# A change to a kernel

A Trainium2 kernel in raw Bass. Each change is traced through the code before it is run; then its result is given, and at the end why.

## The inputs

From the reference program:

~~~python
kernel_name = 'mk_flamingo_gated_d1_seqx_r4_a84ed0'
~~~

The reference program's inputs, by name, type and shape:

~~~text
x: float32 [1, 2048, 256]
ctx_768: float32 [1, 1601, 192]
g_xattn: float32 [1]
g_ffn: float32 [1]
L0_xattn_Wq: float32 [256, 256]
L0_xattn_bq: float32 [256]
L0_xattn_Wk: float32 [192, 256]
L0_xattn_bk: float32 [256]
L0_xattn_Wv: float32 [192, 256]
L0_xattn_bv: float32 [256]
L0_xattn_W1: float32 [256, 512]
L0_xattn_b1: float32 [512]
L0_xattn_W2: float32 [512, 256]
L0_xattn_b2: float32 [256]
L0_ffn_Wg: float32 [256, 16]
L0_ffn_bg: float32 [16]
L0_ffn_w1: float32 [16, 256, 256]
L0_ffn_b1: float32 [16, 1]
L0_ffn_w2: float32 [16, 256, 256]
L0_ffn_b2: float32 [16, 1]
L0_ffn_w3: float32 [16, 256, 256]
L0_ffn_b3: float32 [16, 1]
~~~

## The kernel

This version passes the check below. Parts that the changes do not touch are left out, as marked.

~~~python
import concourse.bass as bass
from concourse import mybir
from contextlib import ExitStack
F32, BF16, U32, I32 = mybir.dt.float32, mybir.dt.bfloat16, mybir.dt.uint32, mybir.dt.int32
ALU, ACT, AX = mybir.AluOpType, mybir.ActivationFunctionType, mybir.AxisListType
T, D, C, S = 2048, 256, 192, 1601
H, DH = 16, 16
FF = 2 * D
EX, TOP = 16, 64
EPS = 1e-5
SCALE = 1.0 / DH ** 0.5
QB = 512
NB = T // QB
HG = 4
NG = H // HG
STEPS = NB * NG
QT = QB // 128
KT = -(-S // 128)
KLAST = S - (KT - 1) * 128
TILES = HG * KT
RING = 3
# ... lines 22 to 24 left out
REST = S - WIDE * 512
# ... lines 26 to 29 left out
PARTS = 3 * DH * 2
LATE_LOADS = 9
HM = 8
CH = C // 2
K_WORDS, Q_WORDS, V_WORDS = HG * S // 2, HG * QB // 2, KT * HG * (DH + 1)
GROUP_WORDS = K_WORDS + Q_WORDS + V_WORDS
EXPERT_WORDS = 2 * D
FIT = [0, 0, 2 * GROUP_WORDS // EXPERT_WORDS, 3 * GROUP_WORDS // EXPERT_WORDS, 3 * EX]
PROJ = ([("k", 0, c, n) for c, n in CHUNKS] + [("k", 1, *CHUNKS[0]), ("q", 0, 0, QB)]
        + [("k", 1, c, n) for c, n in CHUNKS[1:]] + [("q", 1, 0, QB)] + [("q", m, b * QB, QB) for b in range(1, NB) for m in (0, 1)])
NPROJ = len(PROJ)
ON_GPSIMD = [4] + list(range(6, NPROJ))
# ... lines 42 to 49 stand in the diff
TC = 256
NC = (T - QB) // TC
LAST0 = EX * TOP
def offsets():
    p = list(range(128))
    return ([TC * (i % NC) for i in p], [TOP * NC * i for i in p],
            [i % 2 * TOP * EX // 2 + i // 2 - (LAST0 - TOP) for i in p],
            *([T - QB + t * 128 + i for i in p] for t in range(QT)))
# ... lines 58 to 62 left out
def plan(n):
    units = []
    if n >= NG:
        units += MLP_UNITS if n % NG == 0 else LN_UNITS if n % NG == 1 else []
    if n < STEPS - 1:
        units = units + [(NEG_AT, "neg")]
    return sorted(units, key=lambda u: u[0])
def spare_bank_order():
# ... lines 71 to 80 stand in the diff
def ring_bank(j, per_step):
    return 1 if j == per_step - 1 else j % RING
def ring_wait(j, per_step):
    bank = ring_bank(j, per_step)
    before = [k for k in range(j) if ring_bank(k, per_step) == bank]
    if before:
        return before[-1] + 1
    return max(k for k in range(per_step) if ring_bank(k, per_step) == bank) + 1 - per_step
class Step:
    def __init__(self, n0, r=None):
        self.n0, self.r, self.g = n0, r, n0 % NG
    def after(self, k):
        return Step(self.n0 + k, self.r)
# ... lines 94 to 102 stand in the diff
    def halves(self, scale):
        const = self.n0 // 2 * scale
        return const if self.r is None else self.r * (NG // 2 * scale) + const
def wait(eng, sem, value):
    if not isinstance(value, int) or value > 0:
        eng.wait_ge(sem, value)
def run_steps(eng, step):
    for n in range(STEPS):
        step(Step(n))
def row_max_chunks(n0):
    out = []
    for q in range(QT):
        ahead, t = 1 + (q + LEAD) // QT, (q + LEAD) % QT
        if n0 + ahead < STEPS:
            out += [(ahead, t, h, c) for h, c in TILE_CHUNK_KEYS]
    return out
def flamingo(nc, const, x, ctx_t, wq, b_qk, wk, wv, bv, w1, b1, w2, b2, wg, bg, gates, ew, eb, out):
    es = ExitStack()
    with es:
        def sb(name, shape, dt):
            return es.enter_context(nc.sbuf_tensor(name, shape, dt))
        def pb(name, shape, dt):
            return es.enter_context(nc.psum_tensor(name, shape, dt))
        def sem(name):
            return es.enter_context(nc.semaphore(name))
        def dram(name, shape, dt):
            return nc.dram_tensor(name, shape, dt, kind="Internal").ap()
        region = sb("region", [128, 3 * EX * 2 * D], F32)
        k_rows, q_rows, v_cols = [], [], []
        for g in range(NG):
            at = g * GROUP_WORDS
# ... lines 134 to 145 left out
        att_t = xn_t[:, 4 * QB:6 * QB].rearrange("p (k n) -> p k n", k=2)
        xn2_t = xn_t[:, 6 * QB:8 * QB].rearrange("p (k n) -> p k n", k=2)
        ctx_sb = sb("ctx_sb", [128, 2, S], F32)
        logits = ctx_sb[0:EX, :, :].rearrange("p k s -> p (k s)")[:, 0:T]
# ... lines 150 to 157 left out
        wg_sb = sb("wg_sb", [128, 2, EX], F32)
        bg_sb = sb("bg_sb", [EX, 1], F32)
        eb_sb = sb("eb_sb", [128, 3, EX // 2], F32)
        gate_in = sb("gate_in", [128, 2], F32)
        gate = sb("gate", [128, 2], F32)
        eps = sb("eps", [128, 1], F32)
        ident = sb("ident", [128, 128], F32)
        spread = sb("spread", [128, 2, 128], F32)
# ... lines 166 to 171 stand in the diff
        xn2_id = sb("xn2_id", [128, QT * (D + 1)], F32)
        xn2_rows = xn2_id[:, :].rearrange("p (t d) -> p t d", t=QT)
        xn2 = xn2_rows[:, :, 0:D]
        last_id = xn2_id[:, :].bitcast(U32).rearrange("p (t d) -> p t d", t=QT)[:, :, D]
        att_raw = sb("att_raw", [128, 2, QB], F32)
        den = sb("den", [128, H * QB // 128], F32)
        den_inv = sb("den_inv", [128, H * QB // 128], F32)
        rden = sb("rden", [128, QB], F32)
        pv_raw = sb("pv_raw", [128, 2, QB], F32)
# ... lines 181 to 185 left out
        split_own = sb("split_own", [128, 2, 7 * QB // 2], F32)
        def three_parts(buf):
            return buf.bitcast(BF16).rearrange("p (j n) -> p j n", j=3)
        SPLIT = [(buf[:, 0:QB], buf[:, QB:2 * QB], three_parts(buf[:, 2 * QB:7 * QB // 2]))
                 for buf in (p_flat[:, 0:4 * QB], p_flat[:, 4 * QB:8 * QB], split_own[:, 0, :], split_own[:, 1, :])]
        x2_flat, pv_flat = (b[:, :, :].rearrange("p a n -> p (a n)") for b in (x2, pv_raw))
        SPLIT += [(att_raw[:, 0, :], att_raw[:, 1, :], three_parts(pv_flat[:, 0:3 * QB // 2])),
                  (x2_flat[:, 0:QB], x2_flat[:, QB:2 * QB], three_parts(cand_space[:, 0:3 * QB // 2]))]
        q_scr = [dram(f"q_scr{m}", [3, 128, T], BF16) for m in range(2)]
        k_scr = [dram(f"k_scr{m}", [3, 128, S], BF16) for m in range(2)]
        xn2_scr = dram("xn2_scr", [T - QB, D], F32)
        logit_scr = dram("logit_scr", [EX, T - QB], F32)
        cand_scr = dram("cand_scr", [EX * NC, TOP], F32)
# ... lines 199 to 210 stand in the diff
        b2_scaled, x_biased = sem("b2_scaled"), sem("x_biased")
        ln_stat, ln_mean, ln_std, ln_rstd, ln_out = (
            sem("ln_stat"), sem("ln_mean"), sem("ln_std"), sem("ln_rstd"), sem("ln_out"))
        xt_filled, xt_free = sem("xt_filled"), sem("xt_free")
        proj_filled, proj_free, part1_ready = sem("proj_filled"), sem("proj_free"), sem("part1_ready")
        part2_ready = sem("part2_ready")
        split_v, split_g = sem("split_v"), sem("split_g")
        stored = [sem(f"stored{c}") for c in range(NPROJ)]
        k_relaid = [sem(f"k_relaid{g}") for g in range(NG)]
        q_loaded = [sem(f"q_loaded{g}") for g in range(NG)]
        a_filled, a_free, neg_ready = sem("a_filled"), sem("a_free"), sem("neg_ready")
        spare_filled, spare_free = sem("spare_filled"), sem("spare_free")
        neg_split, neg_rows = sem("neg_split"), sem("neg_rows")
        scores_ready, exp_done, pv_done, pv_out = (
            sem("scores_ready"), sem("exp_done"), sem("pv_done"), sem("pv_out"))
# ... lines 226 to 231 stand in the diff
        cand_pos = cand_space[0:EX * NC, TC + TOP:TC + 2 * TOP].bitcast(U32)
        cand_id = cand_space[0:EX * NC, TC + 2 * TOP:TC + 3 * TOP].bitcast(U32)
        cand_e = cand_space[0:EX, TC + 3 * TOP:TC + (3 + NC) * TOP]
        finalists = sb("finalists", [EX, TOP + QB], F32)
        early_pos = sb("early_pos", [EX, TOP], U32)
        top_v = sb("top_v", [EX, TOP], F32)
        top_pos = sb("top_pos", [EX, TOP], U32)
        place = sb("place", [EX, TOP], F32)
        place_tmp = sb("place_tmp", [EX, 2, TOP], F32)
        weight = sb("weight", [EX, TOP], F32)
# ... lines 242 to 247 left out
        token_odd = sb("token_odd", [TOP, PAIRS], U32)
        zeros = sb("zeros", [128, D], F32)
        tok_flat = split_own[:, :, :].rearrange("p a n -> p (a n)")[:, 0:PAIRS * (D + 1)]
# ... lines 251 to 253 left out
        early_ids = sem("early_ids")
# ... lines 255 to 257 left out
        w_in = [sem(f"w_in{l}") for l in range(3)]
        chunk_in, cand_ready, cand_stored, cand_id_stored, cand_e_in = (
            sem("chunk_in"), sem("cand_ready"), sem("cand_stored"), sem("cand_id_stored"), sem("cand_e_in"))
        early_step, early_stored, top_step = sem("early_step"), sem("early_stored"), sem("top_step")
        place_ready, slots_filled, place_in = sem("place_ready"), sem("slots_filled"), sem("place_in")
        sum_ready, weight_ready, weight_in = sem("sum_ready"), sem("weight_ready"), sem("weight_in")
        negtop_ready, top_exp, last_logits = sem("negtop_ready"), sem("top_exp"), sem("last_logits")
        token_in = [sem(f"token_in{a}") for a in range(EX // 2)]
        token_f_ready, odd_filled, odd_ready = sem("token_f_ready"), sem("odd_filled"), sem("odd_ready")
        zeros_ready, odd_zero = sem("zeros_ready"), sem("odd_zero")
        x_gathered = [sem(f"x_gathered{a}") for a in range(EX // 2)]
        t_filled, t_free, l_filled = sem("t_filled"), sem("t_free"), sem("l_filled")
        relu_done, y_ready = sem("relu_done"), sem("y_ready")
        scattered = [sem(f"scattered{h}") for h in range(2)]
        merged = sem("merged")
# ... lines 273 to 279 left out
        block = es.enter_context(nc.Block())
        def part(c, j, n):
            return SPLIT[c % SPLIT_BUFS][2][:, 2 - j if PROJ[c][0] == "k" else j, 0:n]
        NEG_DMAS, ATT_DMAS = 3 * 16, HG * 16
# ... lines 284 to 292 left out
        def _(sp):
# ... lines 294 to 315 left out
            def load_mlp():
# ... lines 317 to 322 left out
                sp.dma_start(wg_sb[:, :, :], wg.rearrange("(k p) o -> p k o", k=2)).then_inc(mlp_in, 16)
                sp.dma_start(bg_sb[:, :], bg).then_inc(mlp_in, 16)
# ... lines 325 to 333 left out
            def relay_k(g):
                m, h0 = g * HG // HM, g * HG % HM
                for c in range(NPROJ):
                    if PROJ[c][:2] == ("k", m):
                        sp.wait_ge(stored[c], 16)
                for row, parts in ((0, 3), (3, 2), (5, 1)):
                    src = k_scr[m][3 - parts:3, :, :].rearrange("j (d h) n -> (j d) h n", h=HM)
                    sp.dma_start(k_rows[g][row * DH:(row + parts) * DH, :, :],
                                 src[:, h0:h0 + HG, :]).then_inc(k_relaid[g], 16)
            def load_q(s):
                m, h0 = s.g * HG // HM, s.g * HG % HM
                for row, parts in ((0, 3), (3, 2), (5, 1)):
                    src = q_scr[m][0:parts, :, :].rearrange("j (d h) n -> (j d) h n", h=HM)
                    sp.dma_start(q_rows[s.g][row * DH:(row + parts) * DH, :, :],
                                 src[:, h0:h0 + HG, bass.ds(s.block(scale=QB), QB)]).then_inc(q_loaded[s.g], 16)
            def put_neg(s):
                for j in range(3):
                    sp.wait_ge(neg_split, s.count(3, j + 1))
                    sp.dma_start(q_rows[s.g][PARTS + j:PARTS + j + 1, :, :].rearrange("p h n -> p (h n)"),
                                 neg_parts[:, j, :]).then_inc(neg_rows, 16)
# ... lines 354 to 366 stand in the diff
                sp.dma_start(rden[0:H, :], den_inv[:, :]).then_inc(rden_ready, 16)
            def store_x2(b):
                wait(sp, spare_free, b.use("w2_1") + 1)
                sp.dma_start(out[bass.ds(b.block(scale=QB), QB), :].rearrange("(t p) d -> p t d", p=128),
                             x2[:, :, :]).then_inc(x2_free, 16)
            def store_xn2(b):
                wait(sp, ln_out, b.block(1, QT) + NB * QT)
                place, rows = ((row_table[LAST0:LAST0 + QB, :], xn2_rows) if b.n0 == STEPS - 1 else
                               (xn2_scr[bass.ds(b.block(scale=QB), QB), :], xn2))
                sp.dma_start(place.rearrange("(t p) d -> p t d", p=128), rows).then_inc(xn2_free, 16)
            def store_logits(b):
                wait(sp, spare_free, b.use("lg") + 1)
                sp.dma_start(logit_scr[:, bass.ds(b.block(scale=QB), QB)],
                             logits[:, bass.ds(b.block(scale=QB), QB)]).then_inc(logit_stored, 16)
# ... lines 381 to 411 left out
            def step(s):
                if s.n0 >= 1:
                    move_attention(s.after(-1))
                if s.n0 == STEPS - 2:
                    sp.wait_ge(logit_stored, 16 * (NB - 1))
# ... lines 417 to 419 left out
                if s.n0 == 1:
                    for c in range(9, NPROJ):
                        sp.wait_ge(stored[c], 16)
                prev = Step(s.n0 - NG, s.r)
                if s.n0 > NG and s.g == 1:
                    store_x2(prev)
                if s.n0 + 2 < STEPS:
# ... lines 427 to 433 stand in the diff
                if s.n0 + 1 < STEPS:
                    put_neg(s.after(1))
            run_steps(sp, step)
            last = Step(STEPS - 1)
            sp.wait_ge(cand_ready, 25)
            sp.dma_start(cand_scr, cand).then_inc(cand_stored, 16)
            sp.dma_start(cand_id_scr.rearrange("(p n) o -> p (n o)", n=TOP), cand_id).then_inc(cand_id_stored, 16)
            sp.wait_ge(cand_stored, 16)
            sp.dma_start(cand_e, cand_scr.rearrange("(e c) n -> e (c n)", e=EX)).then_inc(cand_e_in, 16)
            move_attention(last)
            move_inverses(last)
# ... lines 445 to 450 left out
            store_xn2(last)
            store_x2(last)
        @block.gpsimd
        def _(pool):
            for i, c in enumerate(ON_GPSIMD):
                n = PROJ[c][3]
                full, rest, _ = SPLIT[c % SPLIT_BUFS]
                pool.wait_ge(part1_ready, c + 1)
                pool.tensor_tensor(out=rest[:, 0:n], in0=full[:, 0:n], in1=part(c, 0, n),
                                   op=ALU.subtract).then_inc(split_g, 1)
# ... lines 461 to 472 stand in the diff
                        pool.wait_ge(token_in[a], count)
                    pool.indirect_dma_start(into(a), None, table, bass.IndirectOffsetOnAxis(index[:, a:a + 1], 0),
                                            bounds_check=rows - 1).then_inc(sems[a], 16)
            def id_of(a):
                return token_slot[:, a:a + 1]
# ... lines 478 to 483 left out
            gather(range(PAIRS), id_of, token_in, cand_id_scr, place_slot, EX * NC * TOP, 0)
            pool.wait_ge(xn2_free, 16 * (NB - 1) + 1)
            gather(range(PAIRS), row_of, x_gathered, xn2_scr, token_slot, T - QB, 16)
            pool.tensor_copy(tok_id, token_slot[:, :]).then_inc(early_ids, 1)
            pool.wait_ge(early_stored, 16)
            pool.wait_ge(xn2_free, 16 * NB + 1)
# ... lines 490 to 492 left out
            pool.wait_ge(x2_free, 16 * NB + 1)
# ... lines 494 to 508 left out
            pool.dma_start(out.rearrange("(p t) d -> p (t d)", p=256), odd_sum.rearrange("(p t) d -> p (t d)", p=256),
                           accum_op=ALU.add, max_dma_last_dim=8 * D * 4).then_inc(merged, 16)
            pool.wait_ge(merged, 16)
        @block.scalar
        def _(act):
            act.wait_ge(eps_ready, 1)
            def block_std(b):
                act.wait_ge(ln_mean, QT * (b + 1))
                tiles = slice(b * QT, (b + 1) * QT)
                act.activation(std[:, tiles], moments[:, tiles, 1], ACT.Sqrt, bias=eps[:, :]).then_inc(ln_std, 1)
            def transposed_x(b):
                for k in range(2):
                    act.wait_ge(xt_filled, 2 * b + k + 1)
                    act.activation(xn_tv[:, k, b * QB:(b + 1) * QB], (ps_m if k == 0 else ps_v)[:, :],
                                   ACT.Copy).then_inc(xt_free, 1)
            def projected(c):
# ... lines 525 to 527 left out
                act.wait_ge(proj_filled, fill + 1)
                if c >= SPLIT_BUFS:
                    act.wait_ge(stored[c - SPLIT_BUFS], 16)
                act.activation(full[:, 0:n], ps_s[:, fill % RING, 0:n], ACT.Identity,
                               bias=bqk[:, 0 if kind == "q" else 1, m:m + 1]).then_inc(proj_free, 1)
# ... lines 533 to 538 left out
            def values(v):
                keys = 128 if v < KT - 1 else KLAST
                fill = FILLS.index(("v", v))
                act.wait_ge(proj_filled, fill + 1)
                if v == 0:
                    act.wait_ge(v_ones, NG)
                for g in range(NG):
                    cols = slice(g * HG * DH, (g + 1) * HG * DH)
                    last = act.activation(v_cols[g][0:keys, v, :, 0:DH],
                                          ps_s[0:keys, fill % RING, cols].rearrange("p (h d) -> p h d", h=HG),
                                          ACT.Copy)
                last.then_inc(proj_free, 1)
# ... lines 551 to 573 left out
            for c in range(NPROJ - SPLIT_BUFS, NPROJ):
# ... lines 575 to 577 left out
            def unit(s, name):
                b = Step(s.n0 - NG, s.r)
                ps_m = bank(s, name)
                if name.startswith("w1_"):
                    m = int(name[3])
                    wait(act, spare_filled, b.use(name) + 1)
                    act.activation(hidden[:, m, :], ps_m[:, :], ACT.Relu,
                                   bias=b1_sb[:, m:m + 1]).then_inc(spare_free, 1)
                elif name.startswith("tr"):
                    wait(act, spare_filled, b.use(name) + 1)
                    act.activation(xn2_t[:, int(name[2]), :], ps_m[:, :], ACT.Copy).then_inc(spare_free, 1)
# ... lines 589 to 598 stand in the diff
            def pv_copy(s):
                wait(act, pv_done, s.count(KT, KT))
                if s.n0 >= 2:
                    wait(act, att_moved[s.g % 2], s.halves(ATT_DMAS))
                    wait(act, den_moved[s.g % 2], s.halves(16))
                act.activation(pv_raw[:, s.g % 2, :], ps_v[:, :], ACT.Copy).then_inc(pv_out, 1)
            def step(s):
                units = dict()
                for kt, name in plan(s.n0):
                    units.setdefault(kt, []).append(name)
                for kt in range(KT):
                    keys = 128 if kt < KT - 1 else KLAST
                    for h in range(HG):
                        j = HG * kt + h
                        wait(act, scores_ready, s.count(TILES, j + 1))
                        if h == 0 and s.n0 * KT + kt >= 2:
                            wait(act, pv_done, s.count(KT, kt - 1))
                        act.activation(probs[0:keys, (s.g * KT + kt) % 2, h, :], score_bank(s, j)[0:keys, :], ACT.Exp,
# ... lines 617 to 631 stand in the diff
                unit(past, name)
            act.wait_ge(negtop_ready, 1)
            act.wait_ge(spare_free, len(ORDER))
            act.activation(xn_t[0:EX, 0:T], logits[:, :], ACT.Exp, bias=neg_top,
                           accum_out=exp_sum).then_inc(sum_ready, 1)
            act.wait_ge(place_ready, 2)
            act.activation(weight[:, :], top_v[:, :], ACT.Exp, bias=neg_top).then_inc(top_exp, 1)
            for a, l in RELUS:
                act.wait_ge(l_filled, ITEMS.index((a, l)) + 1)
                act.activation(h_out[:, a, :], ps_l[a % 3][:, 0:D], ACT.Relu,
                               bias=eb_sb[:, l, a:a + 1]).then_inc(relu_done, 1)
# ... lines 643 to 648 stand in the diff
                    dve.bn_stats(stats[:, t0 + t, :], src[:, t, :]).then_inc(ln_stat, 1)
                aggregate(base, t0)
            def aggregate(base, t0=0):
                wait(dve, ln_stat, base + QT)
                if not isinstance(base, int):
                    dve.memset(carrier[:, 0:1], 0.0)
                for t in range(QT):
# ... lines 656 to 662 stand in the diff
                    dve.tensor_scalar(xn2[:, t, :], src[:, t, :], moments[:, t0 + t, 0:1], rstd[:, t0 + t:t0 + t + 1],
                                      ALU.subtract, ALU.mult).then_inc(ln_out, 1)
            def split(c):
                n, i = PROJ[c][3], ON_VECTOR.index(c)
                full, rest, _ = SPLIT[c % SPLIT_BUFS]
                dve.wait_ge(part1_ready, c + 1)
                dve.tensor_tensor(out=rest[:, 0:n], in0=full[:, 0:n], in1=part(c, 0, n),
                                  op=ALU.subtract).then_inc(split_v, 1)
# ... lines 671 to 673 left out
                dve.tensor_tensor(out=part(c, 2, n), in0=rest[:, 0:n], in1=part(c, 1, n),
                                  op=ALU.subtract).then_inc(split_v, 1)
# ... lines 676 to 678 left out
            def x_normal(b):
                if b:
                    dve.wait_ge(xt_filled, 2 * b)
                dve.wait_ge(ln_mean, QT * (b + 1))
                normalise(x_in[:, b * QT:(b + 1) * QT, :], b, QT * b)
            dve.memset(carrier[:, 1:2], 0.0).then_inc(x2_free, 1)
            dve.memset(carrier[:, 2:3], 0.0).then_inc(xn2_free, 1)
            dve.memset(rden[:, :], 0.0).then_inc(rden_zero, 1)
            for g in range(NG):
                dve.memset(v_cols[g][:, :, :, DH:DH + 1], 1.0).then_inc(v_ones, 1)
# ... lines 689 to 707 left out
            def neg_max(s):
                wait(dve, a_free, s.count(ACH, ACH))
                if s.n0 >= 2:
                    wait(dve, spare_filled, Step(s.n0 - 2, s.r).use("neg") + 1)
# ... lines 712 to 714 left out
            def neg_to_parts(s, j):
                if j == 0:
                    wait(dve, spare_filled, s.use("neg") + 1)
                    if s.n0 >= 1:
                        wait(dve, neg_rows, s.count(NEG_DMAS))
                    dve.tensor_copy(neg_parts[:, 0, :], ps_m[0:HG * QT, 0:128]).then_inc(neg_split, 1)
                if j == 1:
                    wait(dve, neg_split, s.count(3, 1))
                    dve.tensor_tensor(out=neg_rest[:, :], in0=ps_m[0:HG * QT, 0:128], in1=neg_parts[:, 0, :],
                                      op=ALU.subtract).then_inc(spare_free, 1)
                if j == 2:
                    wait(dve, spare_free, s.use("neg") + 1)
                    dve.tensor_copy(neg_parts[:, 1, :], neg_rest[:, :]).then_inc(neg_split, 1)
                if j == 3:
                    wait(dve, neg_split, s.count(3, 2))
                    dve.tensor_tensor(out=neg_parts[:, 2, :], in0=neg_rest[:, :], in1=neg_parts[:, 1, :],
                                      op=ALU.subtract).then_inc(neg_split, 1)
            def unit(s, name):
                b = Step(s.n0 - NG, s.r)
                ps_m = bank(s, name)
                if name.startswith("bc"):
                    k = int(name[2])
                    if k == 0:
                        for parity in range(2):
                            wait(dve, att_moved[parity], b.block(1, NG // 2 * ATT_DMAS))
                    wait(dve, spare_filled, b.use(name) + 1)
                    dve.tensor_tensor(out=att_t[:, k, :], in0=ps_m[:, :], in1=att_raw[:, k, :],
                                      op=ALU.mult).then_inc(spare_free, 1)
                elif name.startswith("w2_"):
# ... lines 744 to 749 stand in the diff
                    dve.scalar_tensor_tensor(out=x2[:, tiles, :], in0=ps_m.rearrange("p (t d) -> p t d", t=2),
                                             scalar=gate[:, 0:1],
                                             in1=x_in[:, bass.ds(b.block(scale=QT) + 2 * half, 2), :],
                                             op0=ALU.mult, op1=ALU.add).then_inc(spare_free, 1)
# ... lines 754 to 759 stand in the diff
                if half == 0:
                    wait(dve, ln_out, b.block(0, QT) + NB * QT)
                    wait(dve, ln_mean, b.block(0, QT) + NB * QT)
                for t in (2 * half, 2 * half + 1):
                    dve.bn_stats(stats[:, t, :], x2[:, t, :]).then_inc(ln_stat, 1)
                if half:
                    aggregate(b.block(0, QT) + NB * QT)
            def router_norm(b, half):
                if half == 0:
                    wait(dve, xn2_free, b.block(scale=16) + 1)
                    wait(dve, ln_mean, b.block(1, QT) + NB * QT)
                normalise(x2[:, :, :], b.block() + NB, tiles=range(2 * half, 2 * half + 2))
            def between(s, kt):
                prev = Step(s.n0 - NG, s.r)
                if s.n0 >= NG and s.g == 0 and kt == 2:
                    denominators(prev)
                if s.n0 > NG and s.g == 1:
# ... lines 777 to 784 stand in the diff
            def step(s):
                chunks = row_max_chunks(s.n0)
                neg_from = FIRST_CHUNK[NEG_AT] + HG
                for kt in range(KT):
                    first, after = (min(c, len(chunks)) for c in FIRST_CHUNK[kt:kt + 2])
                    for i in range(first, after):
                        if i == first + HG:
                            between(s, kt)
# ... lines 793 to 798 left out
                    if after - first <= HG:
                        between(s, kt)
                    if kt == NEG_AT and s.n0 == STEPS - 2:
# ... lines 802 to 816 left out
            dve.tensor_scalar(b2_sb[:, :], b2_sb[:, :], gate[:, 0:1], None, ALU.mult).then_inc(b2_scaled, 1)
            dve.tensor_copy(last_id, off[:, 3:3 + QT])
            run_steps(dve, step)
            def top_rounds(values, places, src, done):
                for k in range(TOP // 8):
# ... lines 822 to 826 left out
                    if k == 0 and done is top_step:
                        dve.tensor_scalar(neg_top, top_v[:, 0:1], -1.0, None, ALU.mult).then_inc(negtop_ready, 1)
# ... lines 829 to 831 left out
                dve.wait_ge(done, 3 * TOP // 8)
            dve.wait_ge(chunk_in, 16)
            top_rounds(cand, cand_pos, chunk_logits, cand_ready)
            dve.tensor_scalar(cand_id, cand_pos, off[0:EX * NC, 0:1], None, ALU.add).then_inc(cand_ready, 1)
            dve.wait_ge(cand_e_in, 16)
            top_rounds(finalists[:, 0:TOP], early_pos, cand_e, early_step)
            dve.tensor_scalar(place[:, :], early_pos[:, :], off[0:EX, 1:2], None, ALU.add).then_inc(place_ready, 1)
            dve.wait_ge(slots_filled, 1)
# ... lines 840 to 846 stand in the diff
            for half in range(2):
                router_norm(last, half)
            dve.wait_ge(last_logits, 1)
            top_rounds(top_v, top_pos, finalists[:, :], top_step)
            dve.tensor_scalar(place_tmp[:, 0, :], top_pos[:, :], float(EX // 2 - 1), off[0:EX, 2:3],
                              ALU.mult, ALU.add).then_inc(top_step, 1)
            dve.wait_ge(top_step, 25)
            dve.scalar_tensor_tensor(out=place_tmp[:, 1, :], in0=top_pos[:, :], scalar=float(TOP),
                                     in1=place_tmp[:, 0, :], op0=ALU.is_lt, op1=ALU.mult).then_inc(top_step, 1)
            dve.wait_ge(top_step, 26)
            dve.scalar_tensor_tensor(out=place[:, :], in0=top_pos[:, :], scalar=float(LAST0 - TOP),
                                     in1=place_tmp[:, 1, :], op0=ALU.add, op1=ALU.add).then_inc(place_ready, 1)
# ... lines 859 to 878 left out
            for i, (a, l) in enumerate(ITEMS):
# ... lines 880 to 887 left out
                if l == 2:
                    if a == GROUPS[g][0]:
                        dve.wait_ge(odd_filled, g + 1)
                        dve.tensor_copy(token_odd[:, cols], ps_m[0:TOP, cols]).then_inc(odd_ready, 1)
# ... lines 892 to 894 left out
                    dve.tensor_scalar(y_out[:, a, :], ps_l[a % 3][:, 0:D], eb_sb[:, 2, a:a + 1],
                                      weight_slot[:, a:a + 1], ALU.add, ALU.mult).then_inc(y_ready, 1)
        @block.tensor
        def _(pe):
# ... lines 899 to 901 left out
            def project(c, k):
# ... lines 903 to 908 left out
                if k == 0 and kind == "q":
                    pe.wait_ge(q_in, 16)
                    pe.wait_ge(xt_free, 2 * (c0 // QB) + 2)
                last = pe.matmul(ps_s[:, fill % RING, 0:n], w[0:rows, k, m * 128:(m + 1) * 128],
                                 src[0:rows, k, c0:c0 + n], start=k == 0, stop=k == 1)
                if k:
                    last.then_inc(proj_filled, 1)
            def transpose_x(b, k):
                pe.wait_ge(ln_out, QT * (b + 1))
                if b:
                    pe.wait_ge(xt_free, 2 * b + k - 1)
                for t in range(QT):
                    last = pe.transpose((ps_m if k == 0 else ps_v)[:, t * 128:(t + 1) * 128],
                                        xn2[:, t, k * 128:(k + 1) * 128], ident[:, :])
                last.then_inc(xt_filled, 1)
            def values(v, k):
# ... lines 925 to 930 left out
                last = pe.matmul(ps_s[0:keys, fill % RING, 0:D], ctx_sb[0:rows, k, v * 128:v * 128 + keys],
                                 wv_sb[0:rows, k, :], start=k == 0, stop=k == 1)
                if k:
                    last.then_inc(proj_filled, 1)
            def row_max(s, t, h, c):
                g_local = t * QCHUNKS + TILE_CHUNK_KEYS.index((h, c))
                if g_local == 0:
                    wait(pe, q_loaded[s.g], s.block(1, 3 * 16))
# ... lines 939 to 944 left out
                if h < HG:
                    last = pe.matmul(bank, q_rows[s.g][0:PARTS, h, cols],
                                     k_rows[s.g][0:PARTS, h, c * 512:(c + 1) * 512], start=True, stop=True)
                else:
                    for each in range(HG):
                        last = pe.matmul(bank[:, each * REST:(each + 1) * REST], q_rows[s.g][0:PARTS, each, cols],
                                         k_rows[s.g][0:PARTS, each, WIDE * 512:S], start=True, stop=True)
                last.then_inc(a_filled, 1)
            def transpose_neg(s):
                wait(pe, neg_ready, s.count(1, 1))
                if s.n0:
                    wait(pe, spare_free, s.use("neg"))
                else:
                    pe.wait_ge(xt_free, 2 * NB)
                pe.transpose(ps_m[0:HG * QT, 0:128], negmax[:, s.g % 2, :], ident[:, :]).then_inc(spare_filled, 1)
            def unit(s, name):
                b = Step(s.n0 - NG, s.r)
                ps_m = bank(s, name)
                if name == "neg":
                    return transpose_neg(s.after(1))
                wait(pe, spare_free, b.use(name if s.n0 < STEPS else first_of(name)))
                if name.startswith("bc"):
                    if name == "bc0":
                        wait(pe, rden_ready, b.block(1, 16))
# ... lines 969 to 974 stand in the diff
                elif name.startswith("w2_"):
                    for t in range(2):
                        rows = slice((2 * int(name[3]) + t) * 128, (2 * int(name[3]) + t + 1) * 128)
                        for k in range(4):
                            last = pe.matmul(ps_m[:, t * D:(t + 1) * D], hidden[:, k, rows], w2_sb[:, k, :],
                                             start=k == 0, stop=k == 3)
                elif name.startswith("tr"):
                    k = int(name[2])
                    wait(pe, ln_out, b.block(1, QT) + NB * QT)
                    for t in range(QT):
                        last = pe.transpose(ps_m[:, t * 128:(t + 1) * 128], xn2[:, t, k * 128:(k + 1) * 128],
# ... lines 986 to 992 stand in the diff
                wait(pe, exp_done, s.count(TILES, HG * (kt + 1)))
                if kt == 0 and s.n0:
                    wait(pe, pv_out, s.count(1))
                for h in range(HG):
                    last = pe.matmul(ps_v[32 * h:32 * h + DH + 1, :], v_cols[s.g][0:keys, kt, h, :],
                                     probs[0:keys, (s.g * KT + kt) % 2, h, :], start=kt == 0, stop=kt == KT - 1)
                last.then_inc(pv_done, 1)
            def step(s):
                chunks = row_max_chunks(s.n0)
                todo = iter(chunks)
                def next_chunks(count):
                    for _, (ahead, t, h, c) in zip(range(count), todo):
                        row_max(s.after(ahead), t, h, c)
                for kt in range(KT):
                    keys = 128 if kt < KT - 1 else KLAST
                    for h in range(HG):
                        j = HG * kt + h
                        if s.n0 == STEPS - 1 and RING <= j < 2 * RING:
                            wait(pe, a_free, s.count(ACH, ACH))
                        elif s.n0 * TILES + j >= RING:
                            read = j - 2 * RING + 1 if s.n0 == STEPS - 1 and j >= RING else ring_wait(j, TILES)
# ... lines 1014 to 1031 left out
            for what, i, *k in PROLOGUE:
# ... lines 1033 to 1038 left out
                else:
                    q, h, c = i
                    row_max(Step(q // QT), q % QT, h, c)
                    if i == (QT, 0, 2):
                        transpose_neg(Step(0))
            pe.wait_ge(proj_free, NPROJ + KT)
            pe.wait_ge(ones_in, 16 * NG)
            pe.wait_ge(mlp_in, 16 * LATE_LOADS)
            run_steps(pe, step)
            last, past = Step(STEPS - 1), Step(STEPS)
            times_v(last, KT - 1)
            def to_slots(src, col):
                pairs = ident[0:EX, 0:EX].rearrange("p (a h) -> p h a", h=2)
                for h in range(2):
                    last = pe.matmul(slots[h * TOP:(h + 1) * TOP, col:col + EX // 2], src[:, :], pairs[:, h, :],
                                     start=True, stop=True)
                last.then_inc(slots_filled, 1)
            stay_awake(4)
# ... lines 1057 to 1063 stand in the diff
                unit(past, name)
            pe.wait_ge(spare_free, len(ORDER))
            pe.wait_ge(top_step, 15)
            stay_awake(10)
            pe.wait_ge(place_ready, 2)
            to_slots(place, 0)
# ... lines 1070 to 1072 left out
            def transpose_rows(i):
# ... lines 1074 to 1084 left out
                for k in range(2):
                    last = pe.transpose(ps_t[a % 3][:, k * 128:(k + 1) * 128], src[:, k * 128:(k + 1) * 128],
                                        ident[:, :])
                last.then_inc(t_filled, 1)
            transpose_rows(0)
            for i, (a, l) in enumerate(ITEMS):
# ... lines 1091 to 1100 left out
                for k in range(2):
                    for h in range(2):
                        last = pe.matmul(ps_l[a % 3][h * TOP:(h + 1) * TOP, 0:D], h_in[:, a, k, h * TOP:(h + 1) * TOP],
                                         w_exp[:, l, 2 * a + h, k, :], start=k == 0, stop=k == 1)
                last.then_inc(l_filled, 1)
# ... lines 1106 to 1110 left out
def prologue_order():
    def halves(what, i):
        return [(what, i, 0), (what, i, 1)]
    order = sum((halves("proj", c) for c in range(4)), []) + halves("xt", 0) + halves("proj", 4) + halves("proj", 5)
# ... lines 1115 to 1127 left out
def prologue_order_dve():
    order = [u for u in PROLOGUE if u[0] == "max" or u[0] == "xt" and u[1] and not u[2]]
    for b in range(1, NB):
        at = order.index(("xt", b, 0))
        order.insert(max(0, at - 8), order.pop(at))
    return order
PROLOGUE = prologue_order()
# ... lines 1135 to 1185 left out
~~~

## The check

Each version is built for the chip and then run in the instruction-level simulator with its race detector on. The run must end, and the outputs must be finite and agree with the reference within bounds. A version can fail by a data race, a semaphore race, a deadlock, NaN or inf, wrong values, a read of memory that it has not written, or a refusal by the build. The simulator fills memory that was never written with NaN and refuses most reads of bytes that still belong to an earlier tile.

## Change 1, to the kernel above

~~~diff
--- before.py
+++ after.py
@@ -42,8 +42,9 @@
 ON_VECTOR = [c for c in range(NPROJ) if c not in ON_GPSIMD]
 SPLIT_BUFS = 6
 SPREAD = 0.85
-MLP_UNITS = [(4, "bc0"), (5, "bc1"), (6, "w1_0"), (7, "w1_1"), (8, "w1_2"), (9, "w1_3"), (11, "w2_0"), (12, "w2_1")]
-LN_UNITS = [(5, "tr0"), (6, "tr1"), (8, "lg")]
+BC_UNITS = [(0, "bc0"), (0, "bc1")]
+MLP_UNITS = [(6, "w1_0"), (7, "w1_1"), (8, "w1_2"), (9, "w1_3"), (11, "w2_0"), (12, "w2_1")]
+LN_UNITS = [(6, "tr0"), (7, "tr1"), (9, "lg")]
 NEG_AT = 10
 TILE_CHUNKS = [ACH // KT] * KT
 FIRST_CHUNK = [sum(TILE_CHUNKS[:kt]) for kt in range(KT + 1)]
@@ -71,10 +72,9 @@
     order = [("neg", 0)]
     for n in range(STEPS):
         order += [("neg", n + 1) if u == "neg" else (u, n // NG - 1) for _, u in plan(n)]
-    order += [(u, NB - 1) for _, u in MLP_UNITS + LN_UNITS]
+    order += [(u, NB - 1) for _, u in BC_UNITS + MLP_UNITS + LN_UNITS]
     return {key: k for k, key in enumerate(order)}
 ORDER = spare_bank_order()
-USES_PER_BLOCK = NG + len(MLP_UNITS) + len(LN_UNITS)
 def expert_dmas(layer):
     cuts = sorted({4 * k for k in range(3 * EX // 4)} | {f for f in FIT if f < 3 * EX})
     return sum(layer * EX <= c < (layer + 1) * EX for c in cuts)
@@ -94,9 +94,8 @@
     def count(self, per_step, plus=0):
         const = per_step * self.n0 + plus
         return const if self.r is None else self.r * (per_step * NG) + const
-    def use(self, unit):
-        k = ORDER[(unit, self.n0 if unit == "neg" else self.n0 // NG)]
-        return k if self.r is None else self.r * USES_PER_BLOCK + k
+    def use(self, unit, block=None):
+        return ORDER[(unit, self.n0 if unit == "neg" else self.n0 // NG if block is None else block)]
     def block(self, plus=0, scale=1):
         const = (self.n0 // NG + plus) * scale
         return const if self.r is None else self.r * scale + const
@@ -166,6 +165,7 @@
         stats = sb("stats", [128, T // 128, 6], F32)
         moments = sb("moments", [128, T // 128, 2], F32)
         std = sb("std", [128, T // 128], F32)
+        minus_half = sb("minus_half", [128, QT], F32)
         carrier = sb("carrier", [128, 3], F32)
         rstd = sb("rstd", [128, T // 128], F32)
         x2 = sb("x2", [128, QT, D], F32)
@@ -199,12 +199,14 @@
         cand_id_scr = dram("cand_id_scr", [EX * NC * TOP, 1], U32)
         row_table = dram("row_table", [LAST0 + QB, D + 1], F32)
         odd_sum = dram("odd_sum", [T, D], F32)
+        inv_scr = dram("inv_scr", [H, QB], F32)
         ps_s = pb("ps_s", [128, RING, 512], F32)
         ps_a = pb("ps_a", [128, RING, 512], F32)
         ps_v = pb("ps_v", [128, 512], F32)
         ps_m = pb("ps_m", [128, 512], F32)
         ctx_in, q_in, v_in, mlp_in = sem("ctx_in"), sem("q_in"), sem("v_in"), sem("mlp_in")
         x_loaded = [sem(f"x_loaded{b}") for b in range(NB)]
+        half_ready, var_ready = sem("half_ready"), sem("var_ready")
         gates_in, gates_ready = sem("gates_in"), sem("gates_ready")
         eps_ready, ident_in, ones_in, v_ones, rden_zero = (
             sem("eps_ready"), sem("ident_in"), sem("ones_in"), sem("v_ones"), sem("rden_zero"))
@@ -226,6 +228,8 @@
         att_moved, rden_ready = [sem(f"att_moved{i}") for i in range(2)], sem("rden_ready")
         den_moved, den_inverted = [sem(f"den_moved{i}") for i in range(2)], sem("den_inverted")
         logit_stored = sem("logit_stored")
+        inv_stored, inv_spread, att_scaled = sem("inv_stored"), sem("inv_spread"), sem("att_scaled")
+        inv_rows = split_own[:, 0, 0:2 * QB].rearrange("p (k n) -> p k n", k=2)
         x2_free, xn2_free = sem("x2_free"), sem("xn2_free")
         chunk_logits = cand_space[0:EX * NC, 0:TC]
         cand = cand_space[0:EX * NC, TC:TC + TOP]
@@ -354,13 +358,21 @@
             def move_attention(s):
                 wait(sp, pv_out, s.count(1, 1))
                 if s.g == 0 and s.n0 >= NG:
-                    wait(sp, spare_free, Step(s.n0 - NG, s.r).use("bc1") + 1)
+                    sp.wait_ge(att_scaled, 2 * (s.n0 // NG))
                 sp.dma_start(den[s.g * 128 // NG:(s.g + 1) * 128 // NG, :],
                              pv_raw[DH:128:32, s.g % 2, :]).then_inc(den_moved[s.g % 2], 16)
                 for h in range(HG):
                     r0 = (s.g % 2) * HG * DH + h * DH
                     sp.dma_start(att_raw[r0:r0 + DH, s.g // 2, :],
                                  pv_raw[32 * h:32 * h + DH, s.g % 2, :]).then_inc(att_moved[s.g % 2], 16)
+            def spread_inverses(b):
+                wait(sp, den_inverted, b.block(1))
+                wait(sp, att_scaled, b.block(scale=2))
+                sp.dma_start(inv_scr.rearrange("h (c n) -> (h c) n", n=64), den_inv[:, :]).then_inc(inv_stored, 16)
+                sp.wait_ge(inv_stored, b.block(1, 16))
+                for k in range(2):
+                    sp.dma_start(inv_rows[:, k, :], inv_scr[k * HM:(k + 1) * HM, :].rearrange("h (o n) -> h o n", o=1)
+                                 .broadcast_to([HM, DH, QB])).then_inc(inv_spread, 16)
             def move_inverses(b):
                 sp.wait_ge(rden_zero, 1)
                 wait(sp, den_inverted, b.block(1))
@@ -427,7 +439,7 @@
                     wait(sp, scores_ready, s.count(TILES, -TILES))
                     load_q(s.after(2))
                 if s.n0 >= NG and s.g == 0:
-                    move_inverses(prev)
+                    spread_inverses(prev)
                 if s.n0 > NG and s.g == 1:
                     store_xn2(prev)
                     store_logits(prev)
@@ -461,12 +473,42 @@
                 pool.wait_ge(part2_ready, i + 1)
                 pool.tensor_tensor(out=part(c, 2, n), in0=rest[:, 0:n], in1=part(c, 1, n),
                                    op=ALU.subtract).then_inc(split_g, 1)
+            pool.wait_ge(half_ready, 1)
             pool.wait_ge(b2_scaled, 1)
             for t in range(T // 128):
                 if t == 0:
                     pool.wait_ge(ln_out, T // 128)
                 pool.tensor_tensor(out=x_in[:, t, :], in0=x_in[:, t, :], in1=b2_sb[:, :],
                                    op=ALU.add).then_inc(x_biased, 1)
+            def scale_attention(b):
+                pool.wait_ge(inv_spread, 32 * (b + 1))
+                for parity in range(2):
+                    pool.wait_ge(att_moved[parity], NG // 2 * ATT_DMAS * (b + 1))
+                if b:
+                    pool.wait_ge(spare_filled, Step(NG * b).use("w1_3", b - 1) + 1)
+                else:
+                    pool.wait_ge(proj_filled, NPROJ + KT)
+                for k in range(2):
+                    pool.tensor_tensor(out=att_t[:, k, :], in0=inv_rows[:, k, :], in1=att_raw[:, k, :],
+                                       op=ALU.mult).then_inc(att_scaled, 1)
+            def router_norm(b):
+                pool.wait_ge(ln_mean, QT * (NB + b + 1))
+                pool.tensor_scalar(std[:, 0:QT], moments[:, 0:QT, 1], EPS, None, ALU.add).then_inc(var_ready, 1)
+                pool.wait_ge(var_ready, b + 1)
+                pool.tensor_tensor(out=rstd[:, 0:QT], in0=std[:, 0:QT], in1=minus_half[:, :],
+                                   op=ALU.pow).then_inc(ln_rstd, 1)
+                pool.wait_ge(ln_rstd, NB + b + 1)
+                pool.wait_ge(xn2_free, 16 * b + 1)
+                if b:
+                    pool.wait_ge(spare_filled, Step(NG * b).use("tr1", b - 1) + 1)
+                else:
+                    pool.wait_ge(xt_filled, 2 * NB)
+                for t in range(QT):
+                    pool.tensor_scalar(xn2[:, t, :], x2[:, t, :], moments[:, t, 0:1], rstd[:, t:t + 1],
+                                       ALU.subtract, ALU.mult).then_inc(ln_out, 1)
+            for b in range(NB - 1):
+                scale_attention(b)
+                router_norm(b)
             def gather(pairs, into, sems, table, index, rows, count):
                 for a in pairs:
                     if index is token_slot:
@@ -589,10 +631,15 @@
                 elif name == "lg":
                     wait(act, spare_filled, b.use(name) + 1)
                     if s.n0 == STEPS:
-                        act.activation(finalists[:, TOP:TOP + QB], ps_m[0:EX, :], ACT.Identity,
-                                       bias=bg_sb[:, :]).then_inc(last_logits, 1)
-                    act.activation(logits[:, bass.ds(b.block(scale=QB), QB)], ps_m[0:EX, :], ACT.Identity,
-                                   bias=bg_sb[:, :]).then_inc(spare_free, 1)
+                        for t in range(QT):
+                            last = act.activation(finalists[:, TOP + t * 128:TOP + (t + 1) * 128],
+                                                  ps_m[32 * t:32 * t + EX, 0:128], ACT.Identity, bias=bg_sb[:, :])
+                        last.then_inc(last_logits, 1)
+                    for t in range(QT):
+                        at = b.block(scale=QB) + t * 128
+                        last = act.activation(logits[:, at:at + 128], ps_m[32 * t:32 * t + EX, 0:128], ACT.Identity,
+                                              bias=bg_sb[:, :])
+                    last.then_inc(spare_free, 1)
             def router_std(b):
                 wait(act, ln_mean, b.block(1, QT) + NB * QT)
                 act.activation(std[:, 0:QT], moments[:, 0:QT, 1], ACT.Sqrt, bias=eps[:, :]).then_inc(ln_std, 1)
@@ -617,15 +664,13 @@
                                        scale=SCALE).then_inc(exp_done, 1)
                     if kt == 0 and s.n0 >= 1:
                         pv_copy(s.after(-1))
-                    if kt == 2 and s.n0 > NG and s.g == 1:
-                        router_std(Step(s.n0 - NG, s.r))
                     for name in units.get(kt, []):
                         unit(s, name)
             run_steps(act, step)
             last = Step(STEPS - 1)
             pv_copy(last)
             past = Step(STEPS)
-            for _, name in MLP_UNITS:
+            for _, name in BC_UNITS + MLP_UNITS:
                 unit(past, name)
             router_std(last)
             for _, name in LN_UNITS:
@@ -643,6 +688,7 @@
         @block.vector
         def _(dve):
             dve.memset(zeros[:, :], 0.0).then_inc(zeros_ready, 1)
+            dve.memset(minus_half[:, :], -0.5).then_inc(half_ready, 1)
             dve.memset(eps[:, :], EPS).then_inc(eps_ready, 1)
             def moments_of(src, base, t0=0):
                 for t in range(QT):
@@ -656,7 +702,7 @@
                     dve.bn_aggr(moments[:, t0 + t, :], stats[:, t0 + t, :]).then_inc(ln_mean, 1)
             def normalise(src, blocks_before, t0=0, tiles=range(QT)):
                 if 0 in tiles:
-                    wait(dve, ln_std, blocks_before + 1)
+                    wait(dve, ln_std, min(blocks_before, NB) + 1)
                     dve.reciprocal(rstd[:, t0:t0 + QT], std[:, t0:t0 + QT]).then_inc(ln_rstd, 1)
                     wait(dve, ln_rstd, blocks_before + 1)
                 for t in tiles:
@@ -744,6 +790,7 @@
                     half = int(name[3])
                     if half == 0:
                         wait(dve, x2_free, b.block(scale=16) + 1)
+                        wait(dve, ln_out, b.block(0, QT) + NB * QT)
                         dve.wait_ge(x_biased, T // 128)
                     wait(dve, spare_filled, b.use(name) + 1)
                     tiles = slice(2 * half, 2 * half + 2)
@@ -754,6 +801,7 @@
             def denominators(b):
                 for parity in range(2):
                     wait(dve, den_moved[parity], b.block(1, NG // 2 * 16))
+                wait(dve, inv_stored, b.block(scale=16))
                 dve.reciprocal(den_inv[:, :], den[:, :]).then_inc(den_inverted, 1)
             def router_stats(b, half):
                 wait(dve, spare_free, b.use(f"w2_{half}") + 1)
@@ -777,8 +825,6 @@
                     for half in range(2):
                         if kt == half:
                             router_stats(prev, half)
-                        if kt == 3 + half:
-                            router_norm(prev, half)
                 for at, name in plan(s.n0):
                     if at == kt:
                         unit(s, name)
@@ -840,7 +886,7 @@
             dve.tensor_copy(place_slot[:, :], slots[:, 0:EX // 2]).then_inc(place_in, 1)
             last, past = Step(STEPS - 1), Step(STEPS)
             denominators(last)
-            for _, name in MLP_UNITS:
+            for _, name in BC_UNITS + MLP_UNITS:
                 unit(past, name)
                 if name.startswith("w2_"):
                     router_stats(last, int(name[3]))
@@ -969,6 +1015,8 @@
                     last = pe.matmul(ps_m[:, :], spread[:, int(name[2]), :], rden[:, :], start=True, stop=True)
                 elif name.startswith("w1_"):
                     m = int(name[3])
+                    if m == 0 and s.n0 < STEPS:
+                        pe.wait_ge(att_scaled, b.block(1, 2))
                     for k in range(2):
                         last = pe.matmul(ps_m[:, :], w1_sb[:, k, m * 128:(m + 1) * 128], att_t[:, k, :],
                                          start=k == 0, stop=k == 1)
@@ -986,7 +1034,9 @@
                                             ident[:, :])
                 elif name == "lg":
                     for k in range(2):
-                        last = pe.matmul(ps_m[0:EX, :], wg_sb[:, k, :], xn2_t[:, k, :], start=k == 0, stop=k == 1)
+                        for t in range(QT):
+                            last = pe.matmul(ps_m[32 * t:32 * t + EX, 0:128], wg_sb[:, k, :],
+                                             xn2_t[:, k, t * 128:(t + 1) * 128], start=k == 0, stop=k == 1)
                 last.then_inc(spare_filled, 1)
             def times_v(s, kt):
                 keys = 128 if kt < KT - 1 else KLAST
@@ -1057,7 +1107,7 @@
             pe.wait_ge(place_ready, 1)
             to_slots(place, 0)
             stay_awake(8)
-            for _, name in MLP_UNITS:
+            for _, name in BC_UNITS + MLP_UNITS:
                 unit(past, name)
             stay_awake(10)
             for _, name in LN_UNITS:
~~~

### Trace

1. The hunks in order:
- Constants: BC_UNITS is split from MLP_UNITS; `w1_0` stays at 6; tr0/tr1/lg move to 6/7/9.
- ORDER: the bc units remain only for block NB-1. USES_PER_BLOCK is removed, and `use` takes an optional block.
- SBUF `minus_half` [128,4]; DRAM `inv_scr` [16,512]; semaphores half_ready, var_ready, inv_stored, inv_spread, att_scaled; `inv_rows` is a view of split_own.
- SP: move_attention waits on att_scaled. `spread_inverses` is new and replaces `move_inverses(prev)` in step.
- Pool: `scale_attention` and `router_norm` run for blocks 0 to 2.
- ACT: lg is read from four quadrants, and router_std is gone from the steps.
- DVE: half_ready memset; clamp on ln_std; ln_out wait before w2_0; inv_stored wait in denominators; router_norm gone from the steps.
- PE: att_scaled wait at w1_0; column-tiled lg; the tail runs BC_UNITS first.

2. Constants: NB = 2048/512 = 4, NG = 4, STEPS = 16, KT = 13. `plan(4)` now gives w1_0..w1_3, w2_0, w2_1 and neg. `plan(5)` gives tr0, tr1, lg and neg. ORDER holds no ("bc0", 0..2). Is such a key still looked up? move_attention's `.use("bc1")` is replaced. The remaining printed uses in the steps name w1, w2, tr, lg and neg. In the tail, `past` has block 3, whose bc keys exist. `first_of` is left out.

3. inv_rows layout. den partition is g*32 + 8h + c with 64 columns, so `inv_scr.rearrange("h (c n) -> (h c) n", n=64)` puts head 4g+h in row 4g+h. inv_rows[:, k] partition 16h+d takes row 8k+h. att_raw partition is `(s.g % 2) * HG * DH + h * DH` + d, at k = g//2. The same head meets the same partition. The source has shape [8,16,512] against a destination of [128,512]; the den DMA also pairs [32,64] with [4,512], so equal element counts are what the printed code relies on. Only the source repeats, which is permitted.

4. Could inv_rows, inv_scr or den_inv be overwritten early? Block 1's `wait(sp, att_scaled, b.block(scale=2))` is 2, after both Pool products of block 0, which themselves followed inv_spread 32. The inv_scr read is also finished by then. den_inv is rewritten by DVE after `wait(dve, inv_stored, 16)`. For the last block that wait is 48, which the three stores reach.

5. att_raw and att_t. move_attention(4) waits att_scaled 2, move_attention(8) waits 4, move_attention(12) waits 6; Pool supplies 2 per block and 6 in all. Pool writes att_t for block 1 after spare_filled reaches w1_3 of block 0, whose matmuls are the last readers. PE at w1_0 waits att_scaled 2, 4, 6 for blocks 0, 1, 2. In the tail, `s.n0 < STEPS` is false and the product comes from DVE's bc units.

6. Does the first middle block wait on itself? Step 4: ACT's pv_copy(3) at kt 0, SP moves attention of step 3, DVE inverts at kt 2, SP stores and spreads, Pool multiplies, PE meets att_scaled at kt 6. put_neg(5) sits after the spread on SP and neg is produced at kt 10. There is no cycle here.

7. Pool's router_norm, block 0: ln_mean must reach 4*(4+0+1) = 20, given by DVE's aggregate in step 5. var_ready 1, then ln_rstd 5, each waited before the dependent read. xn2_free >= 1 comes from the carrier memset. ln_out reaches 20, and PE's tr0 wait is block(1,4)+16 = 20. For block 1, `spare_filled` past tr1 of block 0 protects xn2 from PE, and xn2_free 17 protects it from the store. DVE's x2 rewrite waits ln_out 20 at block 1. That addition covers Pool's reads of x2, and moments are covered by the same count in router_stats.

8. The last router norm is on DVE. ln_std: four prologue blocks plus router_std(last) is 5; the clamp gives min(7,4)+1 = 5. ln_rstd: 4 + 3 from Pool + 1 = 8, and the wait is 7+1 = 8. The counts agree.

9. lg writes partitions 0, 32, 64, 96 plus 16 rows of one bank. Four groups are open at once, each in its own quadrant. The Trainium skill's PSUM page says that `first_mm` clears per bank and quadrant on trn2, so the groups do not disturb each other. ACT reads each quadrant at the same offset. finalists columns are 64+128t, in order.

10. The removed call has an increment attached. `move_inverses` ends in `sp.dma_start(rden[0:H, :], den_inv[:, :]).then_inc(rden_ready, 16)`. Before, it ran at steps 4, 8 and 12 and in the tail: 16, 32, 48, 64. After, only `move_inverses(last)` calls it, so rden_ready ends at 16. `spread_inverses` raises inv_stored and inv_spread, not rden_ready. Who waits on rden_ready?

11. PE's unit: `if name == "bc0": wait(pe, rden_ready, b.block(1, 16))`. No hunk touches that line; the PE hunk begins at the matmul after it. In the tail `past = Step(16)`, so b = Step(12) and block(1, 16) = (12//4 + 1)*16 = 64. The single 16-count DMA cannot reach 64. Could a left-out line add 48? Lines 354 to 366 are fully in the diff, the next is the DMA itself, and no printed line gives another increment; the omitted SP lines cannot be read, though `rden_ready` has one visible producer.

12. Consequence: PE runs its loop to step 15, passes to_slots, then stops at bc0 with 16 against 64. DVE waits spare_filled for bc0. ACT's w1_0 also waits spare_filled. SP's store_xn2(last) waits ln_out 32, which DVE never gives. Pool waits for the last xn2_free count. All five stop.

13. Remaining places. minus_half is written before half_ready and Pool waits for it. std columns 0 to 3 are written by Pool only after ln_out 16 showed the prologue's reads done. inv_rows against the last projection stores: step 1 waits stored from 9 on, earlier ones are waited by relay_k or by buffer reuse. tok_flat shares split_own, but its row gathers follow Pool's last product and an xn2_free wait that depends on Pool's later norm. `ALU.pow` as a Pool tensor_tensor operation is not settled by the Trainium skill; a refusal there is a small alternative.

14. Weighing: the middle blocks balance. The certain fault is the count on rden_ready: the producer now runs once while the consumer still expects four. It is met on every schedule, in the tail. The forecast is a hang at PE's bc0, ahead of the less likely build refusal over pow or an unseen race.

Verdict before the run: it deadlocks (chance of passing: 4 in 100).

### Result

The version deadlocked.

~~~text
DeadlockException: Deadlock detected!
simulate(): machine quiescent with 54 timeline(s) still parked — deadlock:
  core 0 I-10352: parked on SemWait { wait: SyncWait { sync_type: semaphore, id: 169, ant_name: Some("rden_ready"), wait_mode: sem_ge_imm, wait_value: Some(64), wait_reg: None }, receive_overhead_ns: 29 }
  core 0 I-2938: parked on SemWait { wait: SyncWait { sync_type: semaphore, id: 159, ant_name: Some("spare_filled"), wait_mode: sem_ge_imm, wait_value: Some(46), wait_reg: None }, receive_overhead_ns: 8 }
[cut]
~~~

## Trying a fix

Steps 10 and 11 found it. The parked wait on `rden_ready` for 64 is PE's tail `bc0`, where `b.block(1, 16)` is 64 while `move_inverses(last)` supplies 16. The parked `spare_filled` wait for 46 matches `w1_0` of block 3, index 45 in `ORDER`, behind it.

~~~diff
--- before.py
+++ after.py
@@ -1012,5 +1012,5 @@
                 if name.startswith("bc"):
                     if name == "bc0":
-                        wait(pe, rden_ready, b.block(1, 16))
+                        pe.wait_ge(rden_ready, 16)
                     last = pe.matmul(ps_m[:, :], spread[:, int(name[2]), :], rden[:, :], start=True, stop=True)
                 elif name.startswith("w1_"):
~~~

The only DMA into `rden` now raises `rden_ready` from 0 to 16, and `bc0` runs once, so 16 means that all its rows have landed. The printed tail counts then agree: `ln_out` 32, `ln_std` 5, `ln_rstd` 8 and `spare_free` up to `len(ORDER)`. The remaining risk is the tail, which the hang hid: the waits behind `bc0` that use the left-out `first_of`, and the column-tiled `lg`, have not yet run there, and the output values were never compared. Chance of passing: 87 in 100.

The patched version passed the check.

The run confirms that 16 on `rden_ready` lets the tail finish, with outputs within bounds and no race reported; the patched version was not run on a chip. The patch cures the fault and gives up no overlap and no part of the change. The forecast's "The only DMA into `rden`" rests on the printed lines, since some SP lines are left out.

## Why change 1 failed

The rule is the code's arithmetic: a wait for at least a count can pass only if the increments that are made add up to at least that count. Before the change `move_inverses` ran for prev at steps 4, 8 and 12 and once for last, so the value derived from the block number was met each time. The Trainium skill's DMA page says that the full 16 means the data has landed. A chip would hang too, since the semaphore could never reach 64.

The trace in hindsight. The forecast was right, and steps 10 and 11 decided it. Step 12's chain behind PE agrees with the parked `spare_filled` wait. Step 11 noted that some SP lines are left out; the message and the pass at 16 fit its reading. The pass of the patched version settles, for the build and simulator only, step 13's doubt over `ALU.pow` on Pool. It also supports the balanced counts of steps 5, 7 and 8 and the quadrant layout of step 9. Step 2 left `first_of` open and step 13 touched unprinted projection lines; neither stopped the patched version.

To carry over. When a change removes some of a producer's calls, list each semaphore that those calls incremented, and compare every remaining wait on these semaphores with the total that is still reached, whether its value is a literal or is derived from the block number.
